# A change to a kernel

A Trainium2 kernel in raw Bass. Each change is traced through the code before it is run; then its result is given, and at the end why.

## The inputs

From the reference program:

~~~python
kernel_name = 'mk_xattn_ffn_d1_seqx_r8_4c5127'
~~~

The reference program's inputs, by name, type and shape:

~~~text
x: float32 [32, 64, 256]
ctx_2048: float32 [32, 64, 256]
L0_xattn_ln_w: float32 [256]
L0_xattn_ln_b: float32 [256]
L0_xattn_wq: float32 [2048, 256]
L0_xattn_wq_scale: float32 []
L0_xattn_q_in_scale: float32 [256]
L0_xattn_wqx: float32 [2048, 256]
L0_xattn_wqx_scale: float32 []
L0_xattn_qx_in_scale: float32 [256]
L0_xattn_wk: float32 [1024, 256]
L0_xattn_wk_scale: float32 []
L0_xattn_k_in_scale: float32 [256]
L0_xattn_wv: float32 [1024, 256]
L0_xattn_wv_scale: float32 []
L0_xattn_v_in_scale: float32 [256]
L0_xattn_w_kv_x: float32 [2048, 256]
L0_xattn_qln_w: float32 [128]
L0_xattn_qln_b: float32 [128]
L0_xattn_kln_w: float32 [128]
L0_xattn_kln_b: float32 [128]
L0_xattn_qxln_w: float32 [128]
L0_xattn_qxln_b: float32 [128]
L0_xattn_kxln_w: float32 [128]
L0_xattn_kxln_b: float32 [128]
L0_xattn_wproj: float32 [256, 4096]
L0_xattn_proj_w_scale: float32 []
L0_xattn_proj_in_scale: float32 []
L0_xattn_proj_smooth: float32 [4096]
L0_ffn_router_w: float32 [256, 8]
L0_ffn_w1: float32 [8, 256, 1024]
L0_ffn_w2: float32 [8, 512, 256]
L0_ffn_w_gate: float32 [256, 1024]
L0_ffn_w_up: float32 [256, 1024]
L0_ffn_w_down: float32 [1024, 256]
~~~

## The kernel

This version passes the check below. Parts that the changes do not touch are left out, as marked.

~~~python
from contextlib import ExitStack
import concourse.bass as bass
from concourse import mybir
F32 = mybir.dt.float32
F16 = mybir.dt.float16
BF16 = mybir.dt.bfloat16
U16 = mybir.dt.uint16
U32 = mybir.dt.uint32
I32 = mybir.dt.int32
ALU = mybir.AluOpType
ACT = mybir.ActivationFunctionType
AX = mybir.AxisListType
RADD = bass.bass_isa.ReduceOp.add
RMAX = bass.bass_isa.ReduceOp.max
P = 128
B, S, H = 32, 64, 256
T = B * S
NT = T // P
# ... lines 19 to 22 left out
BANK = 512
# ... lines 24 to 30 left out
SCALE = float(D) ** -0.5
# ... lines 32 to 35 left out
E, F, SF = 8, 512, 1024
FK = F // P
ET = (2 * T + E * (P - 1)) // P
TURN = 4
CODE = TURN + 2
# ... lines 41 to 46 stand in the diff
AC = CA / (WTOP * XS)
YU = 1 / (CA * WTOP)
# ... lines 49 to 53 left out
JQ, JQX, JK, JV = 0, 1, 2, 3
HLN_Q, HLN_QX, HLN_K, HLN_KX = 0, 1, 2, 3
# ... lines 56 to 62 stand in the diff
        def bank(name, stack=top):
            return stack.enter_context(nc.psum_tensor(name, [P, BANK], F32))
        def sem(name):
            return top.enter_context(nc.semaphore(name))
        x_sb = sb("x_sb", [P, NT, H], F32)
        col = sb("col", [P, NCOL], F32)
        ident = sb("ident", [P, P], F32)
# ... lines 70 to 78 stand in the diff
        ve3 = sb("ve3", [P, NT], F32)
        rs3 = sb("rs3", [P, NT], F32)
        EARLY = 12
        def moments(dve, tiles):
            for t in tiles:
                dve.bn_aggr(mv3[:, t, :], st3[:, t, :]).then_inc(s["mv3_done"], 1)
        def rstd3(pool, n, tiles):
            a, b = tiles.start, tiles.stop
            pool.wait_ge(s["mv3_done"], b)
            pool.tensor_scalar(ve3[:, a:b], mv3[:, a:b, 1], EPS, None, ALU.add).then_inc(s["ve3"], 1)
            pool.wait_ge(s["ve3"], n + 1)
            pool.tensor_tensor(rs3[:, a:b], ve3[:, a:b], neghalf[:, a:b], ALU.pow).then_inc(s["rs3"], 1)
        attn = top.enter_context(ExitStack())
        xq_all = sb("xq", [P, KT, 4, T], F16, attn)
        xq = [xq_all[:, :, j, :] for j in range(4)]
        w_hi = sb("w_hi", [P, KT, NG * BANK], F16, attn)
        w_lo = sb("w_lo", [P, KT, NG * BANK], F16, attn)
        ctxh = sb("ctxh", [P, KT, T], F16, attn)
        ctxl = sb("ctxl", [P, KT, T], F16, attn)
        wproj = sb("wproj", [P, KP, H], F16, attn)
        unit = sb("unit", [P, 5], F32, attn)
# ... lines 100 to 106 stand in the diff
                 "ctxh_done xh_done lnt_done raw_done proj_done norm_done tev_done sub_done sc_done pn_done "
                 "ptev_done pt_done cev_done pv_done catq_done x1_done po_done ssq_done sq_done exp_done rs_done "
                 "mx_done sum_done rc_done clip_done pool_var pool_ve pool_pw ve3 rs3 rw_in zero_set xbuf_zero "
                 "iota_done a_done ones_set before_set mv3_done n3_done xT_done t3_done router_done both_done "
# ... lines 111 to 120 stand in the diff
        def flat(ap):
            return ap.rearrange("p a b -> p (a b)")
        def row(ap, i):
            return flat(ap[:, bass.ds(i, 1), :])
        with ExitStack() as ph:
            cmat = sb("cmat", [P, P], F32, ph)
            ones = sb("ones", [P, P], F32, ph)
            cmat16 = sb("cmat16", [P, P], F16, ph)
            w16 = [sb(f"w16_{m}", [P, HC, H], F16, ph) for m in range(4)]
# ... lines 130 to 154 left out
            block = ph.enter_context(nc.Block())
# ... lines 156 to 165 left out
            def _(sp):
                sp.dma_start(col[:, :], cols).then_inc(s["cols_in"], 16)
                for c in range(4):
                    sp.dma_start(x_sb[:, 4 * c:4 * c + 4, :], x_t[:, 4 * c:4 * c + 4, :]).then_inc(s[f"x_in{c}"], 16)
                sp.wait_ge(s["w16_in1"], 16)
                sp.dma_start(cstage[:, :].rearrange("p (k t) -> p k t", k=KT), ctxT.rearrange("(k p) t -> p k t", p=P))\
                    .then_inc(s["ctx_in"], 16)
                for g in (2, 3):
                    for m in (0, 3):
                        n = wide_index(g, m)
                        sp.dma_start(w32[n][:, :, :], group_rows(g, m)).then_inc(s[f"w32_in{n}"], 16)
            @block.gpsimd
            def _(pool):
                pool.memset(cmat[:, :], -1.0 / D)
                pool.memset(ident[:, :], 0.0).then_inc(s["consts"], 1)
                pool.wait_ge(s["consts"], 1)
                pool.affine_select(out=ident[:, :], in_=ident[:, :], compare_op=ALU.not_equal, fill=1.0, base=0,
                                   pattern=[[-1, P]], channel_multiplier=1)
                pool.affine_select(out=cmat[:, :], in_=cmat[:, :], compare_op=ALU.not_equal, fill=1.0 - 1.0 / D, base=0,
                                   pattern=[[-1, P]], channel_multiplier=1).then_inc(s["consts"], 1)
                pool.memset(ones[:, :], 1.0)
                pool.memset(epsc[:, :], EPS)
                pool.memset(neghalf[:, :], -0.5).then_inc(s["consts"], 1)
                def load16(g, m):
                    pool.dma_start(w16[m][:, :, :], group_rows(g, m)).then_inc(s[f"w16_in{m}"], 16)
                for m in range(4):
                    load16(0, m)
                pool.wait_ge(s["consts"], 3)
                for c in range(NGRP):
                    at = slice(4 * c, 4 * c + 4)
                    pool.wait_ge(s["mv_done"], 4 * c + 4)
                    pool.tensor_scalar(var12[:, at], mv[:, at, 1], 1.0 + EPS, EPS * EPS, ALU.mult, ALU.add)\
                        .then_inc(s["ln_step"], 1)
                    pool.wait_ge(s["ln_step"], c + 1)
                    pool.tensor_tensor(rstd12[:, at], var12[:, at], neghalf[:, at], ALU.pow).then_inc(s["rstd_done"], 1)
                for g in range(1, NGRP):
                    for m in range(4):
                        if not wide(g, m):
                            pool.wait_ge(s["wc_done"], 4 * (g - 1) + m + 1)
                            load16(g, m)
                pool.dma_start(wproj[:, :, :], wprojT.rearrange("p (k n) -> p k n", n=H)).then_inc(s["wproj_in"], 16)
                pool.wait_ge(s["wproj_in"], 16)
            @block.vector
            def _(dve):
# ... lines 210 to 217 left out
                dve.tensor_reduce(ssum[:, :], inssq[:, :, :], axis=AX.X, op=ALU.add).then_inc(s["ssum_done"], 1)
# ... lines 219 to 248 left out
                def statistics(c):
                    dve.wait_ge(s[f"x_in{c}"], 16)
                    for t in range(4 * c, 4 * c + 4):
                        dve.bn_stats(st3[:, t, :], x_sb[:, t, :]).then_inc(s["st_done"], 1)
# ... lines 253 to 270 left out
                def quantize(g, k):
# ... lines 272 to 278 left out
                    dve.tensor_scalar(bits, bits, MAGIC, MAGIC, ALU.add, ALU.subtract).then_inc(s["xq_done"], 1)
# ... lines 280 to 327 left out
            def _(pe):
                def group(g, m):
                    if wide(g, m):
                        n = wide_index(g, m)
                        w, mat = w32[n], (ident if m == 3 else cmat)
                        pe.wait_ge(s[f"w32_in{n}"], 16)
                    else:
                        w, mat = w16[m], (ident16 if m == 3 else cmat16)
                        pe.wait_ge(s[f"w16_in{m}"], 16 * g + 16)
                    after(pe, "wlo_done", 4 * g + m - 1)
                    for k in range(KT):
                        for hd in range(HC):
                            last = pe.matmul(b_w[m % 2][k][:, hd * D:(hd + 1) * D], w[:, hd, k * P:(k + 1) * P], mat[:, :],
                                             start=True, stop=True)
                    last.then_inc(s["wc_done"], 1)
                def transposes(g):
                    pe.wait_ge(s["n2_done"], 4 * g + 4)
                    for k in range(KT):
                        after(pe, "lnt_done", 2 * (g - 1) + k + 1)
                        for t in range(4):
                            last = pe.transpose(tr[k][:, t * P:(t + 1) * P], n2[:, t, k * P:(k + 1) * P], ident[:, :])
                        last.then_inc(s["tr_done"], 1)
                pe.wait_ge(s["consts"], 3)
                pe.wait_ge(s["ssum_done"], 2)
                pe.matmul(b_sum[:, 0:4], ones[:, :], ssum[:, :], start=True, stop=True).then_inc(s["stot_done"], 1)
                pe.wait_ge(s["mats16"], 2)
                for g in range(NGRP):
                    group(g, 0)
                    group(g, 1)
                    transposes(g)
                    group(g, 2)
                    group(g, 3)
                    if g == 0:
                        pe.wait_ge(s["csum_done"], 1)
                        pe.matmul(b_sum[:, 4:6], ones[:, :], csum[:, :], start=True, stop=True).then_inc(s["ctot_done"], 1)
            @block.scalar
            def _(act):
# ... lines 365 to 373 left out
                def high(g, m):
                    gi = group_of(g, m)
                    act.wait_ge(s["wc_done"], 4 * g + m + 1)
                    for k in range(KT):
                        last = act.activation(w_hi[:, k, bass.ts(gi, BANK)], b_w[m % 2][k][:, :], ACT.Copy,
                                              scale=wscale[:, k, bass.ds(gi, 1)])
# ... lines 380 to 406 left out
        with ExitStack() as ph:
# ... lines 408 to 416 left out
            qT = sb("qT", [P, 2, GU * 2, HPG * S], F32, ph)
            v = sb("v", [P, 4, GU, D], F32, ph)
            prob = sb("prob", [P, 2, GU * 2, S], F32, ph)
            mx = sb("mx", [P, 2, GU * 2], F32, ph)
            sm = sb("sm", [P, 2, GU * 2], F32, ph)
            rc = sb("rc", [P, 2, GU * 2], F32, ph)
# ... lines 423 to 429 stand in the diff
            b_pt = bank("b_pt", ph)
# ... lines 431 to 433 left out
            block = ph.enter_context(nc.Block())
            def wide(ap, n):
                return ap.unsqueeze(2).to_broadcast([P, ap.shape[1], n])
            def run_slots(eng, steps, before_tail=None):
                def slot(i, r):
# ... lines 439 to 442 left out
                for N in range(-3, 4):
                    slot(N // 4, N % 4)
                with eng.Fori(1, NT - 1) as i:
                    for r in range(4):
                        slot(i, r)
                if before_tail is not None:
                    before_tail()
                for N in range(4 * (NT - 1), 4 * NT + 2):
# ... lines 451 to 459 stand in the diff
                sp.wait_ge(s["xbuf_zero"], 16 * ET)
            def pe_project(c):
                def step(pe, i, r):
                    n, kind, u = 4 * (4 * i + r) + c, r // 2, r % 2
                    after(pe, "raw_done", n - 1)
                    o = b_pj[c % 2][:, :]
                    at = (8 * kind + (u, 2 + 2 * u, 3 + 2 * u, 6 + u)[c]) * BANK
                    if kind == 1 and c in (0, 3):
# ... lines 468 to 491 left out
            def pe_scores(pe, i, r):
                N = 4 * i + r
# ... lines 494 to 500 left out
            def pe_probT(pe, i, r):
                N = 4 * i + r
# ... lines 503 to 507 left out
            def pe_values(pe, i, r):
                N = 4 * i + r
# ... lines 510 to 526 left out
            def act_raw(c):
                def step(act, i, r):
                    N = 4 * i + r
                    act.wait_ge(s["proj_done"], 4 * N + c + 1)
                    bk = b_pj[c % 2][:, :]
                    if c < NN:
# ... lines 533 to 536 left out
                        act.activation(raw[:, r % 2, c, :], bk, ACT.Copy).then_inc(s["raw_done"], 1)
                    else:
# ... lines 539 to 541 left out
                        act.activation(dst, bk, ACT.Copy, scale=unit[:, j:j + 1]).then_inc(s["raw_done"], 1)
                return step
            def act_tev(c):
                def step(act, i, r):
                    N, kind = 4 * i + r, r // 2
# ... lines 547 to 565 left out
            def act_ptev(act, i, r):
                N = 4 * i + r
                act.wait_ge(s["pt_done"], N + 1)
                after(act, "pv_done", N - 1)
                act.activation(flat(probT[:, r % 2, :, :]), b_pt[:, :], ACT.Copy).then_inc(s["ptev_done"], 1)
            def dve_squares(c):
                def step(dve, i, r):
# ... lines 573 to 575 left out
                    dve.tensor_reduce(ssq[:, r % 2, c, :], sq[:, (r * NN + c) % 2, :].rearrange("p (a b) -> p a b", b=D),
                                      axis=AX.X, op=ALU.add).then_inc(s["ssq_done"], 1)
                return step
            def dve_norm(c):
                def step(dve, i, r):
                    N = 4 * i + r
# ... lines 582 to 589 left out
            def dve_max(dve, i, r):
                N = 4 * i + r
                sc = b_sc[:, :].rearrange("p (a b) -> p a b", b=S)
                dve.wait_ge(s["sc_done"], N + 1)
                dve.tensor_reduce(mx[:, r % 2, :], sc, axis=AX.X, op=ALU.max).then_inc(s["mx_done"], 1)
            def dve_sub(dve, i, r):
                N = 4 * i + r
# ... lines 597 to 601 left out
            def dve_sum(dve, i, r):
                dve.wait_ge(s["exp_done"], 4 * i + r + 1)
                dve.tensor_reduce(sm[:, r % 2, :], prob[:, r % 2, :, :], axis=AX.X, op=ALU.add).then_inc(s["sum_done"], 1)
# ... lines 605 to 611 left out
            def dve_cat(dve, i, r):
                N = 4 * i + r
# ... lines 614 to 621 left out
            def dve_clip(dve, i, r):
                N = 4 * i + r
# ... lines 624 to 627 left out
            def dve_round(dve, i, r):
                dst = flat(catq[:, r % 2, :, :]).bitcast(U16)
                dve.wait_ge(s["clip_done"], 4 * i + r + 1)
                dve.tensor_scalar(dst, dst, MAGIC, MAGIC, ALU.add, ALU.subtract).then_inc(s["catq_done"], 1)
# ... lines 632 to 638 left out
            def dve_stats(dve, i, r):
                if r == 3:
                    dve.wait_ge(s["x1_done"], i + 1)
                    dve.bn_stats(row(st3, i), row(x_sb, i)).then_inc(s["st3_done"], 1)
            def pool_rstd(q):
                def step(pool, i, r):
                    N, kind = 4 * i + r, r // 2
# ... lines 646 to 654 left out
                    pool.tensor_tensor(vareps[:, r % 2, c, :], var[:, r % 2, c, :],
                                       epsc[:, 0:1].unsqueeze(2).to_broadcast(shape), ALU.add).then_inc(s["pool_ve"], 1)
                    pool.wait_ge(s["pool_ve"], e)
                    pool.tensor_tensor(root[:, r % 2, c, :], vareps[:, r % 2, c, :],
                                       neghalf[:, 0:1].unsqueeze(2).to_broadcast(shape), ALU.pow).then_inc(s["pool_pw"], 1)
# ... lines 660 to 666 left out
            def _(pe):
                run_slots(pe, [(1, pe_scores), (2, pe_transpose(0)), (3, pe_project(0)), (3, pe_project(1)), (2, pe_transpose(1)), (0, pe_probT), (-1, pe_values), (2, pe_transpose(2)), (3, pe_project(2)), (-2, pe_out), (3, pe_project(3))])
            @block.scalar
            def _(act):
                run_slots(act, [(2, act_tev(0)), (1, act_exp), (3, act_raw(0)), (3, act_raw(1)), (2, act_tev(1)), (0, act_ptev), (2, act_tev(2)), (0, act_weight_squares), (3, act_raw(2)), (3, act_raw(3))])
            @block.vector
            def _(dve):
                def early():
                    dve.wait_ge(s["st3_done"], EARLY)
                    moments(dve, range(EARLY))
                run_slots(dve, [(1, dve_max), (1, dve_sub), (2, dve_norm(1)), (2, dve_norm(2)), (3, dve_squares(0)), (3, dve_squares(1)), (1, dve_sum), (1, dve_recip), (1, dve_prob), (-1, dve_cat), (-1, dve_clip), (-1, dve_round), (3, dve_squares(2)), (3, dve_norm(0)), (-2, dve_residual), (-2, dve_stats)], early)
                dve.wait_ge(s["st3_done"], NT)
# ... lines 679 to 690 stand in the diff
        w1h = sb("w1h", [P, E, KT * 2 * F], F16, moe)
        w1l = sb("w1l", [P, E, KT * 2 * F], F16, moe)
# ... lines 693 to 699 stand in the diff
            NGT = T // BANK
            NF = SF // P
# ... lines 702 to 715 left out
            assert NT * E == P
            rw = sb("rw", [P, KT, E], F32, ph)
# ... lines 718 to 726 stand in the diff
            ntj = sb("ntj", [P, E], I32, ph)
            escan = [sb(f"escan{n}", [P, E], F32, ph) for n in range(4)]
            base = sb("base", [P, E], F32, ph)
            base2 = sb("base2", [P, E], F32, ph)
            posf = sb("posf", [P, 2, NT], F32, ph)
# ... lines 732 to 752 left out
            b_y = [bank(f"b_y{n}", ph) for n in range(4)]
            b_t3 = [b_g, b_u]
            b_lg, b_rank, b_tot, b_wt = b_y
            block = ph.enter_context(nc.Block())
            def run_slots3(eng, steps, between=None):
                def slot(g, f):
# ... lines 759 to 777 left out
            def expert_piece(g, f):
# ... lines 779 to 781 left out
                if m < 2:
                    at = slice(m * PIECE, (m + 1) * PIECE)
                    high, low = (w[:, bass.ds(e, 1), at].rearrange("p a b -> p (a b)") for w in (w1h, w1l))
                else:
                    high, low = row(w2h, e), row(w2l, e)
                return n, m, 16 * (2 * g + h) + 48, wsc[:, bass.ds(3 + 2 * e + m // 2, 1)], high, low
            @block.sync
            def _(sp):
                def load(n):
                    after(sp, "wl_done", n - 2)
                    sp.dma_start(stage[n % 3][:, :], ffw[n, :, :]).then_inc(s[f"wst_in{n % 3}"], 16)
# ... lines 793 to 824 stand in the diff
                dve.tensor_tensor(wjob[:, 3:NJ:2], wsum[:, 6:NPC:3], wsum[:, 7:NPC:3], ALU.add)
                dve.tensor_copy(wjob[:, 4:NJ:2], wsum[:, 8:NPC:3]).then_inc(s["wjob_done"], 1)
            def dve_scales_end(dve):
# ... lines 828 to 830 left out
                dve.tensor_scalar(wshift[:, :].bitcast(U32), whalf[:, :].bitcast(U32), 1, None, ALU.logical_shift_right)\
                    .then_inc(s["wsc_step"], 1)
                dve.wait_ge(s["wsc_step"], 2)
                dve.tensor_scalar(wroot[:, :].bitcast(U32), wshift[:, :].bitcast(U32), EXPONENT, None, ALU.bitwise_and)\
# ... lines 835 to 841 left out
            def dve_low(dve, piece):
                n, buf, came, scale, high, low = piece
# ... lines 844 to 846 left out
            def act_high(act, piece):
                n, buf, came, scale, high, low = piece
                act.wait_ge(s[f"wst_in{buf}"], came)
                act.activation(high, stage[buf][:, :], ACT.Copy, scale=scale).then_inc(s["wh_done"], 1)
            @block.tensor
            def _(pe):
# ... lines 853 to 860 left out
                pe.wait_ge(s["wjob_done"], 1)
# ... lines 862 to 876 left out
                def up(pe, g, f):
# ... lines 878 to 885 left out
                    last.then_inc(s["gu_done"], 1)
                def down(pe, g, f):
                    n = NF * g + f
                    pe.wait_ge(s["al_done"], n + 1)
                    if f == 0:
                        if isinstance(g, int) and g == 0:
                            pe.wait_ge(s["wl_done"], 6)
                            pe.wait_ge(s["counts_read"], 1)
# ... lines 894 to 901 left out
                def counts(f):
# ... lines 903 to 910 left out
            def _(act):
                for g in range(NGT):
                    act.wait_ge(s["n3_done"], 4 * g + 4)
                    act.activation(xn[:, 4 * g:4 * g + 4, 0:H], n3[g % 2], ACT.Copy, scale=XS).then_inc(s["xnh_done"], 1)
                    for k in range(KT):
                        act.wait_ge(s["t3_done"], 2 * g + k + 1)
                        act.activation(xh[:, k, g * BANK:(g + 1) * BANK], b_t3[g % 2][k][:, :], ACT.Copy, scale=XS)\
                            .then_inc(s["xh_done"], 1)
                        after(act, "router_done", g)
                        act.activation(xT[:, k, :], b_t3[g % 2][k][:, :], ACT.Copy).then_inc(s["xT_done"], 1)
                    if g == 0:
                        act.wait_ge(s["wsc_done"], 1)
                        act_high(act, shared_piece(0))
                        act_high(act, shared_piece(1))
                        act_high(act, shared_piece(2))
                    if g == 1:
                        act_high(act, shared_piece(3))
                    if g == 2:
                        act_high(act, shared_piece(4))
                        act_high(act, shared_piece(5))
                act.wait_ge(s["gap_done"], 1)
                act.activation(egap[:, :], gap[:, :], ACT.Exp).then_inc(s["egap_done"], 1)
                act.wait_ge(s["us_done"], 4)
                def gate(act, g, f):
                    n = NF * g + f
                    act.wait_ge(s["gu_done"], n + 1)
                    after(act, "a_done", n - 1)
                    act.activation(sg[f % 2][:, :], b_g[f % 2][:, :], ACT.Silu, scale=us[:, 0:1]).then_inc(s["sg_done"], 1)
                def weights(act, g, f):
                    if f % 4 < 3:
                        act_high(act, expert_piece(g, f))
                def high(act, g, f):
                    n = NF * g + f
                    act.wait_ge(s["a_done"], n + 1)
                    after(act, "ys_done", n - AB + 1)
                    act.activation(ah[f % AB][:, :], a32[f % 2][:, :], ACT.Copy).then_inc(s["ah_done"], 1)
                run_slots3(act, [(0, gate), (0, weights), (0, high)])
            @block.vector
            def _(dve):
                steps = [0]
                def link(ins):
                    steps[0] += 1
                    ins.then_inc(s["route_step"], 1)
                    dve.wait_ge(s["route_step"], steps[0])
# ... lines 955 to 968 left out
                for g in range(NGT):
                    dve.wait_ge(s["xnh_done"], g + 1)
                    dve.scalar_tensor_tensor(xn[:, 4 * g:4 * g + 4, H:2 * H], n3[g % 2], XS,
                                             xn[:, 4 * g:4 * g + 4, 0:H], ALU.mult, ALU.subtract).then_inc(s["xn_done"], 1)
# ... lines 973 to 1006 left out
                dve.tensor_tensor(both, hot[0], hot[1], ALU.add).then_inc(s["both_done"], 1)
# ... lines 1008 to 1013 left out
                def scores():
# ... lines 1015 to 1018 left out
                def counts():
                    dve.wait_ge(s["rank_done"], 1)
                    dve.tensor_copy(scan[0], b_tot[:, 0:NT * E].rearrange("p (a b) -> p a b", b=E))
                    dve.tensor_copy(rank, b_rank[:, 0:NT * E].rearrange("p (a b) -> p a b", b=E))\
                        .then_inc(s["counts_read"], 1)
                    dve.wait_ge(s["counts_read"], 1)
                def scans():
# ... lines 1026 to 1036 left out
                    link(dve.tensor_tensor(base[:, :], escan[3][:, :], escan[0][:, :], ALU.subtract))
                    link(dve.tensor_scalar(base2[:, :], base[:, :], float(P), None, ALU.mult))
                def rows():
                    link(dve.tensor_tensor(where, scan[4], scan[0], ALU.subtract))
                    link(dve.tensor_tensor(where2, where, rank, ALU.add))
                    link(dve.tensor_tensor(where3, where2, base2[:, :].unsqueeze(1).to_broadcast([P, NT, E]), ALU.add))
                    for j in range(2):
                        last = dve.tensor_tensor(picked[j], hot[j], where3, ALU.mult)
                    link(last)
# ... lines 1046 to 1056 stand in the diff
                    link(dve.tensor_tensor(past[:, :, :], iota_f[:, :].unsqueeze(2).to_broadcast([P, ET, E]),
                                           escan[3][:, :].unsqueeze(1).to_broadcast([P, ET, E]), ALU.is_ge))
                    link(dve.tensor_reduce(eidx[:, :], past[:, :, :], axis=AX.X, op=ALU.add))
                    dve.memset(eidx7[:, ET:ET + CODE], 0.0)
                    link(dve.tensor_scalar(eidx7[:, 0:ET], eidx[:, :], float(E - 1), None, ALU.min))
                    def digit(n):
                        return eidx7[:, n:n + ET:TURN]
                    link(dve.tensor_copy(codef[CODE - 1][:, :], digit(CODE - 1)))
                    for n in range(CODE - 2, -1, -1):
                        link(dve.scalar_tensor_tensor(codef[n][:, :], codef[n + 1][:, :], float(E), digit(n),
                                                      ALU.mult, ALU.add))
                    dve.tensor_copy(ecode[:, :], codef[0][:, :])
                    link(dve.tensor_tensor(ehot[:, :, :], iota_f[:, 0:E].unsqueeze(1).to_broadcast([P, ET, E]),
# ... lines 1070 to 1076 stand in the diff
                    dve.scalar_tensor_tensor(al[f % AB][:, :], a32[f % 2][:, :], 1.0, ah[f % AB][:, :],
                                             ALU.mult, ALU.subtract).then_inc(s["al_done"], 1)
                def product(dve, g, f):
                    n = NF * g + f
                    dve.wait_ge(s["sg_done"], n + 1)
                    after(dve, "al_done", n - 1)
# ... lines 1083 to 1087 left out
                def outputs(dve, g, f):
                    if f == NF - 1:
                        dve.wait_ge(s["ys_done"], NF * g + NF)
                        for t in range(4):
                            xi = row(x_sb, 4 * g + t)
                            dve.scalar_tensor_tensor(xi, b_y[t][:, 0:H], us[:, 2:3], xi, ALU.mult, ALU.add)\
# ... lines 1094 to 1096 left out
        normed.close()
        with ExitStack() as ph:
# ... lines 1099 to 1112 stand in the diff
            up1i = sb("up1i", [P, ET], F32, ph)
            up2 = sb("up2", [P, ET], F32, ph)
            ug = sb("ug", [P, ET], F32, ph)
# ... lines 1116 to 1121 stand in the diff
            b_x = ph.enter_context(nc.psum_tensor("b_x", [P, 2, 2 * H], F16))
            b_g = [bank(f"b_eg{n}", ph) for n in range(2)]
            b_u = [bank(f"b_eu{n}", ph) for n in range(2)]
            b_y = bank("b_ey", ph)
            block = ph.enter_context(nc.Block())
            x_rows = xbuf.rearrange("(t p) d -> p t d", p=P)
            def slots(eng, slot):
                for t in range(TURN):
                    slot(t, t % 2)
                with eng.Fori(1, NQT) as q:
                    for n in range(TURN):
                        slot(TURN * q + n, n % 2)
                for t in range(NQT * TURN, ET):
                    slot(t, t % 2)
            def exists(t):
# ... lines 1137 to 1157 stand in the diff
                def gather_T(t, n, m):
                    if m == 0:
                        pe.wait_ge(s["xg_in"], 16 * (t // TURN + 1) if isinstance(t, int) else 16 // TURN * t + 16)
                    after(pe, "gl_done", t)
                    for k in range(2 * KT):
                        last = pe.transpose(b_x[:, 0, k * P:(k + 1) * P], row(xg, t)[:, k * P:(k + 1) * P], ident16[:, :])
# ... lines 1164 to 1175 left out
                def product_T(t, n):
# ... lines 1177 to 1181 left out
                    last.then_inc(s["aT_done"], 1)
                def second(t, n, e):
                    pe.wait_ge(s["aTl_done"], t + 1)
# ... lines 1185 to 1221 left out
            def _(act):
                def high(t, n):
                    act.wait_ge(s["gT_done"], t + 1)
                    after(act, "eh_done", t - 1)
                    act.activation(gh[n][:, :], b_x[:, 0, 0:H], ACT.Copy).then_inc(s["gh_done"], 1)
                def gate(t, n):
                    act.wait_ge(s["eh_done"], t + 1)
                    act.activation(sg[n][:, :], b_g[n][:, :], ACT.Silu, scale=ug[:, bass.ds(t, 1)])\
                        .then_inc(s["esg_done"], 1)
                def split(t, n):
                    act.wait_ge(s["ea_done"], t + 1)
                    after(act, "aT_done", t - 1)
                    act.activation(ah[n][:, :], a32[n][:, :], ACT.Copy).then_inc(s["eah_done"], 1)
                def high_T(t, n):
                    act.wait_ge(s["aT_done"], t + 1)
                    after(act, "ey_done", t - 1)
# ... lines 1238 to 1244 stand in the diff
                high(1, 1)
                gate(0, 0)
                split(0, 0)
                high(2, 0)
                gate(1, 1)
                split(1, 1)
                high_T(0, 0)
                def slot(t, n):
                    if exists(t + 2):
                        gate(t + 2, n)
                    if exists(t + 3):
                        high(t + 3, 1 - n)
                    if exists(t + 2):
                        split(t + 2, n)
                    output(t, n)
                    if exists(t + 1):
                        high_T(t + 1, 1 - n)
                slots(act, slot)
            @block.vector
            def _(dve):
                for n, o in ((3, up1), (4, up2)):
                    tm = (tmp, tmp2)[n - 3]
                    pw = upow[:, n:3 + 2 * E:2].unsqueeze(1).to_broadcast([P, ET, E])
                    dve.tensor_tensor(tm[:, :, :], ehot[:, :, :], pw, ALU.mult).then_inc(s["unit_step"], 1)
                dve.wait_ge(s["unit_step"], 2)
                dve.tensor_reduce(up1[:, :], tmp[:, :, :], axis=AX.X, op=ALU.add).then_inc(s["unit_step"], 1)
                dve.tensor_reduce(up2[:, :], tmp2[:, :, :], axis=AX.X, op=ALU.add).then_inc(s["unit_step"], 1)
                dve.wait_ge(s["unit_step"], 4)
                dve.tensor_scalar(ug[:, :], up1[:, :], 1 / (WTOP * XS), None, ALU.mult)
                dve.reciprocal(up1i[:, :], up1[:, :])
                dve.tensor_tensor(uy0[:, :], up1[:, :], up1[:, :], ALU.mult).then_inc(s["unit_step"], 1)
                dve.wait_ge(s["unit_step"], 5)
                dve.tensor_scalar(uu[:, :], up1i[:, :], AC, None, ALU.mult)
                dve.scalar_tensor_tensor(uy[:, :], uy0[:, :], YU, up2[:, :], ALU.mult, ALU.mult)\
                    .then_inc(s["units_done"], 1)
                dve.wait_ge(s["units_done"], 1)
# ... lines 1281 to 1286 stand in the diff
                    dve.scalar_tensor_tensor(a32[n][:, :], b_u[n][:, :], uu[:, bass.ds(t, 1)], sg[n][:, :],
                                             ALU.mult, ALU.mult).then_inc(s["ea_done"], 1)
                def split(t, n):
                    dve.wait_ge(s["eah_done"], t + 1)
                    dve.scalar_tensor_tensor(al[n][:, :], a32[n][:, :], 1.0, ah[n][:, :], ALU.mult, ALU.subtract)\
                        .then_inc(s["eal_done"], 1)
                def low_T(t, n):
                    dve.wait_ge(s["aTh_done"], t + 1)
                    dve.tensor_copy(aTl[n][:, :], b_a[:, 1, :]).then_inc(s["aTl_done"], 1)
# ... lines 1296 to 1303 left out
                def slot(t, n):
# ... lines 1305 to 1309 left out
                        split(t + 2, n)
# ... lines 1311 to 1344 stand in the diff
    from concourse.bass_utils import run_bass_kernel_spmd as run
    def tr(a):
        return np.ascontiguousarray(np.asarray(a).T)
    def columns(name):
        return np.asarray(inputs[name]).reshape(-1, P).T
    def scalar(name):
        return np.broadcast_to(np.asarray(inputs[name]).reshape(1, 1), (P, 1))
# ... lines 1352 to 1362 left out
    arrays = {
# ... lines 1364 to 1366 left out
        "w_all": np.ascontiguousarray(w_all.reshape(-1, HC, D, H).transpose(0, 2, 1, 3)).reshape(-1, D, HC * H),
        "wprojT": np.ascontiguousarray(tr(inputs[a + "wproj"]).reshape(KP, P, H).transpose(1, 0, 2)).reshape(P, KP * H),
    }
    w1, w2, w_gate, w_up, w_down = (np.asarray(inputs["L0_ffn_" + n]) for n in ("w1", "w2", "w_gate", "w_up", "w_down"))
    def pieces(w):
        return w.reshape(-1, PIECE // w.shape[1], P, w.shape[1]).transpose(0, 2, 1, 3).reshape(-1, P, PIECE)
    experts = [part for e in range(E) for part in (pieces(w1[e]), pieces(w2[e]))]
    arrays["router_w"] = np.ascontiguousarray(inputs["L0_ffn_router_w"])
    arrays["ffw"] = np.ascontiguousarray(np.concatenate([pieces(w_gate), pieces(w_up), pieces(w_down)] + experts))
# ... lines 1376 to 1382 stand in the diff
~~~

## The check

Each version is built for the chip and then run in the instruction-level simulator with its race detector on. The run must end, and the outputs must be finite and agree with the reference within bounds. A version can fail by a data race, a semaphore race, a deadlock, NaN or inf, wrong values, a read of memory that it has not written, or a refusal by the build. The simulator fills memory that was never written with NaN and refuses most reads of bytes that still belong to an earlier tile. The race detector takes semaphore waits and drains, with what follows from them, as order. Queue order serves between TensorE's matmuls and transposes, except in the row-tile case below; on another engine it does not order a compute instruction's write after an earlier compute instruction's read, whatever the distance. It also counts as data races, when nothing orders them, two engines on one PSUM bank and 32-partition quadrant, reads included; two matmuls from different row tiles of one tiling mode into one bank and quadrant; and two Pool instructions in which different Q7 cores both read or both write the same 16 partitions, the cores being counted from each operand's start partition. A wait on an engine's compute instruction covers its earlier compute instructions. Most reads of SBUF or PSUM bytes last written under another tensor's name are refused, padding included.

## Change 1, to the kernel above

~~~diff
--- before.py
+++ after.py
@@ -41,6 +41,7 @@
 NJ = 3 + 2 * E
 PIECE = 1024
 NPC = 6 + 3 * E
+ROW = 2 * H + 4
 XS = 2.0 ** 8
 WTOP = 2.0 ** 12
 CA = 2.0 ** 5
@@ -56,7 +57,7 @@
 def build(nc, x, ctxT, cols, w_all, wprojT,
           router, ffw, out):
     x_t = x.rearrange("p (n d) -> p n d", d=H)
-    out_t = out.rearrange("p (n d) -> p n d", d=H)
+    out_t = out[0:T, :].rearrange("(n p) d -> p n d", p=P)
     with ExitStack() as top:
         def sb(name, shape, dt, stack=top):
             return stack.enter_context(nc.sbuf_tensor(name, shape, dt))
@@ -70,9 +71,7 @@
         epsc = sb("epsc", [P, 1], F32)
         neghalf = sb("neghalf", [P, NT], F32)
         ident16 = sb("ident16", [P, P], F16)
-        xbuf = nc.dram_tensor("xbuf", [ET * P, 2 * H], F16, kind="Internal").ap()
-        ybuf = nc.dram_tensor("ybuf", [2 * T + ET * P, H], F32, kind="Internal").ap()
-        home = nc.dram_tensor("home", [P * ET, 1], I32, kind="Internal").ap()
+        xbuf = nc.dram_tensor("xbuf", [ET * P, ROW // 2], U32, kind="Internal").ap()
         wsum = sb("wsum", [P, NPC], F32)
         st3 = sb("st3", [P, NT, 6], F32)
         mv3 = sb("mv3", [P, NT, 2], F32)
@@ -100,7 +99,7 @@
         unit2 = sb("unit2", [P, 5], F32, attn)
         rsm = sb("rsm", [P, KP], F32, attn)
         cout = sb("cout", [P, 1], F32, attn)
-        names = ("spare_done spare_set goes_in xg_in aT_done aTh_done aTl_done wst_in1 wst_in0 cscaled w16_in0 "
+        names = ("share_set xg_in aT_done aTh_done aTl_done wst_in1 wst_in0 cscaled w16_in0 "
                  "w16_in1 w16_in2 w16_in3 w32_in0 w32_in1 w32_in2 w32_in3 mats16 wproj_in cols_in wc_done consts ctx_in "
                  "y_done q16_done xq_done wlo_done whi_done "
                  "small_done st_done t_done ssum_done stot_done sstep sinv_done wsq4_done csum_done ctot_done wscale_done n2_done tr_done ctx_step "
@@ -111,10 +110,9 @@
                  "rank_done xl_done gap_done egap_done route_step st3_done xn_done xnh_done scattered wl_done "
                  "wsc_step wsc_done wh_done al_done x2_done us_done sg_done ah_done ys_done "
                  "gu_done ysb_done gT_done y_out gl_done ea_done eh_done eal_done ey_done gh_done esg_done "
-                 "eah_done units_done unit_step sum_a sum_b out_done counts_read ctx_2048 pos_done wjob_done "
+                 "eah_done units_done unit_step x_out counts_read ctx_2048 pos_done wjob_done "
                  "wsq_done wtot_done nst_in wst_in2 x ln_step mv_done rstd_done x_in0 x_in1 x_in2 x_in3").split()
         s = {n: sem(n) for n in names}
-        back_in = [sem(f"back_in{c}") for c in range(NT // 2)]
         def after(eng, name, count):
             if not (isinstance(count, int) and count <= 0):
                 eng.wait_ge(s[name], count)
@@ -423,7 +421,7 @@
             probT = sb("probT", [P, 2, GU, P], F32, ph)
             cat16 = sb("cat16", [P, GU * HPG, P], BF16, ph)
             catq = sb("catq", [P, 2, GU * HPG, P], F16, ph)
-            zero = sb("zero", [P, 2 * H], F16, ph)
+            zero = sb("zero", [P, ROW], F16, ph)
             nst = sb("nst", [P, PIECE], F32, ph)
             b_pj = [bank(f"b_pj{n}", ph) for n in range(2)]
             b_tr = bank("b_tr", ph)
@@ -451,9 +449,9 @@
                     slot(N // 4, N % 4)
             @block.sync
             def _(sp):
-                sp.wait_ge(s["zero_set"], 1)
+                sp.wait_ge(s["zero_set"], 2)
                 with sp.Fori(0, ET) as t:
-                    sp.dma_start(xbuf[bass.ts(t, P), :], zero[:, :]).then_inc(s["xbuf_zero"], 16)
+                    sp.dma_start(xbuf[bass.ts(t, P), :], zero[:, :].bitcast(U32)).then_inc(s["xbuf_zero"], 16)
                 for n in range(NPC):
                     after(sp, "wsq_done", n)
                     sp.dma_start(nst[:, :], ffw[n, :, :]).then_inc(s["nst_in"], 16)
@@ -679,12 +677,14 @@
             @block.gpsimd
             def _(pool):
                 pool.memset(zero[:, :], 0.0).then_inc(s["zero_set"], 1)
+                pool.wait_ge(s["zero_set"], 1)
+                pool.iota(zero[:, 2 * H:2 * H + 2].bitcast(I32), pattern=[[0, 1]], base=T, channel_multiplier=1)\
+                    .then_inc(s["zero_set"], 1)
                 run_slots(pool, [(3, pool_rstd(0)), (3, pool_rstd(1))])
                 rstd3(pool, 0, range(EARLY))
         attn.close()
         moe = top.enter_context(ExitStack())
         pos = sb("pos", [P, 2, NT], U32, moe)
-        score = sb("score", [P, 2, NT], F32, moe)
         ecode = sb("ecode", [P, -(-ET // TURN)], I32, moe)
         ehot = sb("ehot", [P, ET, E], F32, moe)
         upow = sb("upow", [P, 3 + 2 * E], F32, moe)
@@ -693,7 +693,7 @@
         w2h = sb("w2h", [P, E, FK * H], F16, moe)
         w2l = sb("w2l", [P, E, FK * H], F16, moe)
         normed = moe.enter_context(ExitStack())
-        xn = sb("xn", [P, NT, 2 * H], F16, normed)
+        xn = sb("xn", [P, NT, ROW], F16, normed)
         xh = sb("xh", [P, KT, T], F16, normed)
         xl = sb("xl", [P, KT, T], F16, normed)
         with ExitStack() as ph:
@@ -718,9 +718,9 @@
             top8 = sb("top8", [P, NT, 8], F32, ph)
             idx8 = sb("idx8", [P, NT, 8], U32, ph)
             idxf = sb("idxf", [P, NT, 2], F32, ph)
-            plow, ptile, hpos = (sb(n, [P, 2, NT], U32, ph) for n in ("plow", "ptile", "hpos"))
-            own = sb("own", [P, 2, NT], I32, ph)
-            spare = sb("spare", [P, ET], I32, ph)
+            score = sb("score", [P, 2, NT], F32, ph)
+            own = xn[:, :, 2 * H:2 * H + 2].bitcast(I32)
+            share = xn[:, :, 2 * H + 2:ROW].bitcast(F32)
             iota_i = sb("iota_i", [P, ET], I32, ph)
             iota_f = sb("iota_f", [P, ET], F32, ph)
             nti = sb("nti", [P, E], I32, ph)
@@ -793,32 +793,29 @@
                 for n in range(3):
                     load(n)
                 sp.dma_start(rw[:, :, :], router.rearrange("(k p) e -> p k e", p=P)).then_inc(s["rw_in"], 16)
-                sp.wait_ge(s["spare_done"], 1)
-                sp.dma_start(home.rearrange("(p t) o -> p (t o)", p=P), spare[:, :]).then_inc(s["spare_set"], 16)
                 for n in range(3, NPC):
                     load(n)
             @block.gpsimd
             def _(pool):
                 pool.memset(ones, 1.0).then_inc(s["ones_set"], 1)
                 rstd3(pool, 1, range(EARLY, NT))
-                pool.iota(spare[:, :], pattern=[[P, ET]], base=2 * T, channel_multiplier=1).then_inc(s["spare_done"], 1)
-                pool.iota(own[:, :, :], pattern=[[1, 2], [2 * P, NT]], base=0, channel_multiplier=2)
+                pool.iota(own, pattern=[[P, NT], [0, 1]], base=0, channel_multiplier=1)
                 pool.iota(iota_i[:, :], pattern=[[1, ET]], base=0, channel_multiplier=0).then_inc(s["iota_done"], 1)
                 pool.wait_ge(s["ones_set"], 1)
                 pool.affine_select(out=before, in_=ones, compare_op=ALU.is_gt, fill=0.0, base=0,
                                    pattern=[[1, P]], channel_multiplier=-1).then_inc(s["before_set"], 1)
                 pool.wait_ge(s["before_set"], 1)
                 pool.wait_ge(s["pos_done"], 1)
-                pool.wait_ge(s["spare_set"], 16)
-                for t in range(NT):
-                    for slot in range(2):
+                for slot in range(2):
+                    after(pool, "scattered", 16 * NT * slot)
+                    pool.tensor_copy(share, score[:, slot, :].unsqueeze(2)).then_inc(s["share_set"], 1)
+                    pool.wait_ge(s["share_set"], slot + 1)
+                    for t in range(NT):
+                        pool.wait_ge(s["gu_done"], (NT * slot + t) // 2 + 3)
                         pool.indirect_dma_start(xbuf[:, :],
                                                 bass.IndirectOffsetOnAxis(ap=pos[:, slot, t:t + 1], axis=0),
-                                                xn[:, t, :], None).then_inc(s["scattered"], 16)
-                        pool.indirect_dma_start(home[:, :],
-                                                bass.IndirectOffsetOnAxis(ap=hpos[:, slot, t:t + 1], axis=0),
-                                                own[:, slot, t:t + 1], None).then_inc(s["scattered"], 16)
-                pool.wait_ge(s["scattered"], 16 * 4 * NT)
+                                                xn[:, t, :].bitcast(U32), None).then_inc(s["scattered"], 16)
+                pool.wait_ge(s["scattered"], 16 * 2 * NT)
             def dve_scales(dve):
                 dve.wait_ge(s["wsq_done"], NPC)
                 dve.tensor_tensor(wjob[:, 0:3], wsum[:, 0:6:2], wsum[:, 1:6:2], ALU.add)
@@ -1046,11 +1043,7 @@
                     for j in range(2):
                         last = dve.tensor_reduce(posf[:, j, :], picked[j], axis=AX.X, op=ALU.add)
                     link(last)
-                    link(dve.tensor_copy(pos[:, :, :], posf[:, :, :]))
-                    dve.tensor_scalar(plow[:, :, :], pos[:, :, :], P - 1, None, ALU.bitwise_and)
-                    link(dve.tensor_scalar(ptile[:, :, :], pos[:, :, :], 7, None, ALU.logical_shift_right))
-                    dve.scalar_tensor_tensor(hpos[:, :, :], plow[:, :, :], float(ET), ptile[:, :, :], ALU.mult, ALU.add)\
-                        .then_inc(s["pos_done"], 1)
+                    dve.tensor_copy(pos[:, :, :], posf[:, :, :]).then_inc(s["pos_done"], 1)
                     dve.wait_ge(s["pos_done"], 1)
                 def tiles():
                     past = ehot
@@ -1070,7 +1063,7 @@
                                            eidx7[:, 0:ET].unsqueeze(2).to_broadcast([P, ET, E]), ALU.is_equal))
                 def routing(f):
                     if f < 5:
-                        (counts, scans, rows, scores, tiles)[f]()
+                        (counts, scores, scans, rows, tiles)[f]()
                 def low(dve, g, f):
                     n = NF * g + f
                     dve.wait_ge(s["ah_done"], n + 1)
@@ -1099,14 +1092,13 @@
             NQT = ET // TURN
             REST = ET - NQT * TURN
             assert REST >= 3 and TURN % 2 == 0
-            xg = sb("xg", [P, ET, 2 * H], F16, ph)
+            xg = sb("xg", [P, ET, ROW], F16, ph)
             gh = [sb(f"gh{n}", [P, KT * P], F16, ph) for n in range(2)]
             gl = [sb(f"gl{n}", [P, KT * P], F16, ph) for n in range(2)]
             sg = [sb(f"esg{n}", [P, BANK], F32, ph) for n in range(2)]
             a32 = [sb(f"ea{n}", [P, BANK], F32, ph) for n in range(2)]
             ah = [sb(f"eah{n}", [P, BANK], F16, ph) for n in range(2)]
             al = [sb(f"eal{n}", [P, BANK], F16, ph) for n in range(2)]
-            goes = sb("goes", [P, ET], I32, ph)
             tmp = sb("tmp", [P, ET, E], F32, ph)
             tmp2 = sb("tmp2", [P, ET, E], F32, ph)
             up1 = sb("up1", [P, ET], F32, ph)
@@ -1116,6 +1108,7 @@
             uu = sb("uu", [P, ET], F32, ph)
             uy0 = sb("uy0", [P, ET], F32, ph)
             uy = sb("uy", [P, ET], F32, ph)
+            uys = sb("uys", [P, ET], F32, ph)
             aTh = [sb(f"aTh{n}", [P, FK * P], F16, ph) for n in range(2)]
             aTl = [sb(f"aTl{n}", [P, FK * P], F16, ph) for n in range(2)]
             b_a = ph.enter_context(nc.psum_tensor("b_a", [P, 2, FK * P], F16))
@@ -1137,21 +1130,22 @@
                 return not isinstance(t, int) or t < ET
             @block.sync
             def _(sp):
-                sp.dma_start(xg[:, 0:TURN, :], x_rows[:, 0:TURN, :]).then_inc(s["xg_in"], 16)
-                sp.dma_start(goes[:, :], home.rearrange("(p t) o -> p (t o)", p=P)).then_inc(s["goes_in"], 16)
+                sp.dma_start(xg[:, 0:TURN, :].bitcast(U32), x_rows[:, 0:TURN, :]).then_inc(s["xg_in"], 16)
+                sp.dma_start(out_t, x_sb[:, :, :]).then_inc(s["x_out"], 16)
                 with sp.Fori(1, NQT) as q:
                     sp.wait_ge(s["xg_in"], 16 * q)
-                    sp.dma_start(xg[:, bass.ds(TURN * q, TURN), :], x_rows[:, bass.ds(TURN * q, TURN), :])\
+                    sp.dma_start(xg[:, bass.ds(TURN * q, TURN), :].bitcast(U32), x_rows[:, bass.ds(TURN * q, TURN), :])\
                         .then_inc(s["xg_in"], 16)
                 sp.wait_ge(s["xg_in"], 16 * NQT)
-                sp.dma_start(xg[:, NQT * TURN:ET, :], x_rows[:, NQT * TURN:ET, :]).then_inc(s["xg_in"], 16)
+                sp.dma_start(xg[:, NQT * TURN:ET, :].bitcast(U32), x_rows[:, NQT * TURN:ET, :]).then_inc(s["xg_in"], 16)
             @block.gpsimd
             def _(pool):
-                pool.wait_ge(s["goes_in"], 16)
+                pool.wait_ge(s["x_out"], 16)
                 for t in range(ET):
                     pool.wait_ge(s["ysb_done"], t + 1)
-                    pool.indirect_dma_start(ybuf[:, :], bass.IndirectOffsetOnAxis(ap=goes[:, t:t + 1], axis=0),
-                                            xg[:, t, :].bitcast(F32), None).then_inc(s["y_out"], 16)
+                    after(pool, "y_out", 16 * t)
+                    pool.indirect_dma_start(out[:, :], bass.IndirectOffsetOnAxis(ap=xg[:, t, 2 * H:2 * H + 2].bitcast(I32), axis=0),
+                                            xg[:, t, 0:2 * H].bitcast(F32), None, compute_op=ALU.add).then_inc(s["y_out"], 16)
                 pool.wait_ge(s["y_out"], 16 * ET)
             @block.tensor
             def _(pe):
@@ -1238,7 +1232,7 @@
                     act.activation(aTh[n][:, :], b_a[:, 0, :], ACT.Copy).then_inc(s["aTh_done"], 1)
                 def output(t, n):
                     act.wait_ge(s["ey_done"], t + 1)
-                    act.activation(row(xg, t).bitcast(F32), b_y[:, 0:H], ACT.Copy, scale=uy[:, bass.ds(t, 1)])\
+                    act.activation(row(xg, t)[:, 0:2 * H].bitcast(F32), b_y[:, 0:H], ACT.Copy, scale=uys[:, bass.ds(t, 1)])\
                         .then_inc(s["ysb_done"], 1)
                 act.wait_ge(s["units_done"], 1)
                 high(0, 0)
@@ -1281,6 +1275,8 @@
                 def low(t, n):
                     dve.wait_ge(s["gh_done"], t + 1)
                     dve.tensor_copy(gl[n][:, :], b_x[:, 0, H:2 * H]).then_inc(s["gl_done"], 1)
+                    dve.tensor_tensor(uys[:, bass.ds(t, 1)], uy[:, bass.ds(t, 1)],
+                                      row(xg, t)[:, 2 * H + 2:ROW].bitcast(F32), ALU.mult)
                 def product(t, n):
                     dve.wait_ge(s["esg_done"], t + 1)
                     after(dve, "eal_done", t - 1)
@@ -1311,34 +1307,6 @@
                     if exists(t + 1):
                         low_T(t + 1, 1 - n)
                 slots(dve, slot)
-        with ExitStack() as ph:
-            CT = 2
-            back = sb("back", [P, NT, 2, H], F32, ph)
-            y_t = ybuf[0:2 * T, :].rearrange("(n p s) d -> p n s d", p=P, s=2)
-            block = ph.enter_context(nc.Block())
-            @block.sync
-            def _(sp):
-                for c in range(NT // CT):
-                    sp.dma_start(back[:, c * CT:(c + 1) * CT, :, :], y_t[:, c * CT:(c + 1) * CT, :, :])\
-                        .then_inc(back_in[c], 16)
-            @block.vector
-            def _(dve):
-                for c in range(NT // CT):
-                    dve.wait_ge(back_in[c], 16)
-                    for t in range(c * CT, (c + 1) * CT):
-                        dve.scalar_tensor_tensor(back[:, t, 0, :], back[:, t, 0, :], score[:, 0, t:t + 1], x_sb[:, t, :],
-                                                 ALU.mult, ALU.add).then_inc(s["sum_a"], 1)
-                    for t in range(c * CT, (c + 1) * CT):
-                        dve.wait_ge(s["sum_a"], t + 1)
-                        dve.scalar_tensor_tensor(x_sb[:, t, :], back[:, t, 1, :], score[:, 1, t:t + 1], back[:, t, 0, :],
-                                                 ALU.mult, ALU.add).then_inc(s["sum_b"], 1)
-            @block.scalar
-            def _(act):
-                for c in range(NT // CT):
-                    act.wait_ge(s["sum_b"], CT * (c + 1))
-                    act.dma_start(out_t[:, c * CT:(c + 1) * CT, :], x_sb[:, c * CT:(c + 1) * CT, :])\
-                        .then_inc(s["out_done"], 16)
-                act.wait_ge(s["out_done"], 16 * (NT // CT))
 def kernel(**inputs):
     import numpy as np
     import concourse.bacc as bacc
@@ -1376,7 +1344,7 @@
     nc = bacc.Bacc("TRN2", target_bir_lowering=False, num_devices=1)
     args = [nc.dram_tensor(f"in_{n}", v.shape, mybir.dt.from_np(v.dtype), kind="ExternalInput").ap()
             for n, v in arrays.items()]
-    out = nc.dram_tensor("out_0", (P, NT * H), F32, kind="ExternalOutput").ap()
+    out = nc.dram_tensor("out_0", (T + P, H), F32, kind="ExternalOutput").ap()
     build(nc, *args, out)
     r = run(nc, [{f"in_{n}": v for n, v in arrays.items()}], core_ids=[0])
-    return np.ascontiguousarray(r.results[0]["out_0"].reshape(P, NT, H).transpose(1, 0, 2)).reshape(B, S, H)
+    return np.ascontiguousarray(r.results[0]["out_0"][:T]).reshape(B, S, H)
~~~

### Trace

1. Hunks in order.
- `ROW = 516` fp16 elements, 1032 bytes.
- `out_t` views rows 0..2047 of `out` as `(n p) d`.
- `xbuf` becomes U32 `[ET*P, 258]`; `ybuf` and `home` go.
- Semaphores: `share_set` and `x_out` come; `spare_*`, `goes_in`, `sum_a`, `sum_b`, `out_done`, `back_in` go.
- `zero` widens to `ROW`; SP waits for `zero_set` 2; Pool adds an iota into `zero[:, 512:514]`.
- `score` moves from the `moe` stack to the routing phase.
- `xn` widens; `own` and `share` are views of its tail.
- The scatter loop runs slot by slot, with a copy into `share` and waits on `gu_done`.
- `pos_done` moves to the `pos` copy; the routing order becomes counts, scores, scans, rows, tiles.
- `xg` widens; `goes` goes; `uys` is new.
- SP copies `x_sb` to `out_t`; Pool scatter-adds `xg` rows into `out`.
- `output` scales by `uys`; DVE `low` writes `uys`.
- The final phase goes; `out` is `(T + P, H)`.

2. Constants. T = 2048, NT = 16, ET = (4096 + 1016) // 128 = 39, NQT = 9, REST = 3, NGT = 4, NF = 8. The row pitch 1032 is a multiple of 4. The index sits at byte 1024 and the share at byte 1028, so both 4-byte views are aligned.

3. `zero`. The memset raises `zero_set` to 1, Pool waits for 1, and the iota writes T + p and raises it to 2. SP waits for 2 before its 39 DMAs. Unused `xbuf` rows therefore hold zero data, index 2048 + p and share 0.0. The Pool wait orders the two writes.

4. `own`. The iota with `pattern=[[P, NT], [0, 1]]` gives 128t + p, the row of token (n = t, p) in `out_t`. It has no increment of its own. Pool later waits on `before_set` 1, raised by its own later `affine_select`, which covers the iota before any scatter is issued. ACT and DVE write `xn` columns 0..511 only, disjoint from the tail.

5. `score` and `share`. Is `score` complete when Pool copies it? `scores` now runs at f = 1 and `rows` at f = 3. `pos_done` rides on a later DVE instruction, and `pool.wait_ge(s["pos_done"], 1)` covers the earlier ones. The body of `scores` is left out.
Slot 0: `after` with count 0 is skipped, the copy raises `share_set` to 1, Pool waits for 1, and 16 scatters follow. Slot 1: Pool waits for `scattered` 256. Only 16 DMAs have been issued, so 256 means all have finished reading `xn`, and the overwrite of `share` is ordered. The last wait is 512, which equals 32 × 16.

6. `gu_done` waits. Slot 0 needs 3 at t = 0 and 10 at t = 15; slot 1 needs 11 at t = 0 and 31 // 2 + 3 = 18 at t = 15. `up` supplies NGT × NF = 32 increments. No printed PE, ACT or DVE line of this phase waits on `scattered` or `share_set`, so no cycle forms.

7. The `out` copy. `sp.dma_start(out_t, x_sb)` runs in a new block after the phase that last wrote `x_sb`. `pool.wait_ge(s["x_out"], 16)` precedes the first add. Trip 0 skips the `y_out` wait, trip 1 waits for 16, trip 38 waits for 608, and the end wait is 624. One add is in flight at a time, as the Trainium skill's page "DMA: Bandwidth & Descriptors" requires of accumulating DMAs on the same bytes. The issuing engine is Pool, the one that may accumulate.

8. Unique indices. A tile belongs to one expert and a token's two picks differ, so real tokens are unique in a tile. Padding rows use 2048 + p, one per partition, also unique and below 2176.

9. `uys`, and the read of the share. `low(t)` increments `gl_done` on the copy and then issues `dve.tensor_tensor(uys[...], uy[...], row(xg, t)[:, 514:516])` with no increment.
- The read of `xg` tile t follows `gh_done` t + 1, `gT_done` t + 1 and PE's `xg_in` wait, so the tile has landed.
- `uy` is covered by `dve.wait_ge(s["units_done"], 1)`.
- ACT reads `uys[t]` after `ey_done` t + 1. `second(t)` waits for `aTl_done` t + 1, raised by DVE's `low_T(t)`. That instruction depends, through `aTh_done`, `aT_done` and the first matmuls, on `gl` of tile t, so it stands after `low(t)` in the DVE stream. A wait on it covers the `uys` write.
- `output` writes columns 0..511 of the tile, disjoint from the share and the index.
- Pool's read of the index follows `ysb_done` t + 1, which is downstream of the same `xg_in` wait.
These accesses are ordered.

10. Scaling. The old sum was x + score0·y0 + score1·y1. The new one adds (uy·share)·b_y twice onto x, the same value up to rounding. In padding rows share is 0.0 and `b_y` comes from zero inputs, so the addend is 0.

11. Who writes `out` rows 2048..2175? The destination of the add is `out[:, :]`, all 2176 rows. The only plain write is `out_t = out[0:T, :]`. No printed line writes rows T..T+127, and the version before the change wrote `out` only in the removed phase, with another shape. An accumulating DMA reads its destination before writing it, as the same DMA page states.
Are padding rows certain? 39 × 128 = 4992 rows against 2T = 4096 assignments leaves 896 padding rows for any routing. Each carries index 2048 + p from step 3, so the adds read never-written rows of `out` on every schedule. The simulator holds NaN there, and NaN + 0 is NaN, written back into `out_0`. In the old code the spare rows of `ybuf` took plain writes and were never read.
The host keeps `[:T]`, so the returned array is finite. The read itself happens inside the run. Whether an unwritten DRAM read is reported as such or as a NaN, the Trainium skill does not say.

12. Space and removed waits. `xg` grows by 39 × 8 = 312 bytes and `uys` takes the 156 bytes of `goes`; `xn` grows by 128 bytes while five index tiles go. The removed phase held `goes_in`, `back_in`, `sum_a`, `sum_b` and `out_done` waits; completion of `out` now rests on `x_out` 16 and `y_out` 624, both awaited by Pool.

13. Weighing. The semaphore counts, ordering and alignment close in steps 2 to 9. A build refusal of the strided index view or of `compute_op` is not shown by any printed line. The fault of step 11 is certain: the first expert tile with padding makes the accumulate read rows of `out` that the kernel never wrote. The forecast is a read of unwritten memory, with NaN on the way as the next likeliest report, and a pass only if that read goes unreported because the host slice drops those rows.

Verdict before the run: it reads memory that it has not written, or goes out of bounds (chance of passing: 40 in 100).

### Result

The version passed the check. It also gave the right result on a Trainium2 chip.

## Why change 1 passed

A near version produced NaN or inf:

~~~text
NonfiniteError: xn has 2 nan elements, 0.0030281007751937986%
~~~

From that version to this one (the hunks that bear on the fault; one other is left out):

~~~diff
--- before.py
+++ after.py
@@ -72,5 +72,5 @@
         neghalf = sb("neghalf", [P, NT], F32)
         ident16 = sb("ident16", [P, P], F16)
-        xbuf = nc.dram_tensor("xbuf", [ET * P, ROW], F16, kind="Internal").ap()
+        xbuf = nc.dram_tensor("xbuf", [ET * P, ROW // 2], U32, kind="Internal").ap()
         wsum = sb("wsum", [P, NPC], F32)
         st3 = sb("st3", [P, NT, 6], F32)
@@ -452,5 +452,5 @@
                 sp.wait_ge(s["zero_set"], 2)
                 with sp.Fori(0, ET) as t:
-                    sp.dma_start(xbuf[bass.ts(t, P), :], zero[:, :]).then_inc(s["xbuf_zero"], 16)
+                    sp.dma_start(xbuf[bass.ts(t, P), :], zero[:, :].bitcast(U32)).then_inc(s["xbuf_zero"], 16)
                 for n in range(NPC):
                     after(sp, "wsq_done", n)
@@ -815,5 +815,5 @@
                         pool.indirect_dma_start(xbuf[:, :],
                                                 bass.IndirectOffsetOnAxis(ap=pos[:, slot, t:t + 1], axis=0),
-                                                xn[:, t, :], None).then_inc(s["scattered"], 16)
+                                                xn[:, t, :].bitcast(U32), None).then_inc(s["scattered"], 16)
                 pool.wait_ge(s["scattered"], 16 * 2 * NT)
             def dve_scales(dve):
@@ -1131,12 +1131,12 @@
             @block.sync
             def _(sp):
-                sp.dma_start(xg[:, 0:TURN, :], x_rows[:, 0:TURN, :]).then_inc(s["xg_in"], 16)
+                sp.dma_start(xg[:, 0:TURN, :].bitcast(U32), x_rows[:, 0:TURN, :]).then_inc(s["xg_in"], 16)
                 sp.dma_start(out_t, x_sb[:, :, :]).then_inc(s["x_out"], 16)
                 with sp.Fori(1, NQT) as q:
                     sp.wait_ge(s["xg_in"], 16 * q)
-                    sp.dma_start(xg[:, bass.ds(TURN * q, TURN), :], x_rows[:, bass.ds(TURN * q, TURN), :])\
+                    sp.dma_start(xg[:, bass.ds(TURN * q, TURN), :].bitcast(U32), x_rows[:, bass.ds(TURN * q, TURN), :])\
                         .then_inc(s["xg_in"], 16)
                 sp.wait_ge(s["xg_in"], 16 * NQT)
-                sp.dma_start(xg[:, NQT * TURN:ET, :], x_rows[:, NQT * TURN:ET, :]).then_inc(s["xg_in"], 16)
+                sp.dma_start(xg[:, NQT * TURN:ET, :].bitcast(U32), x_rows[:, NQT * TURN:ET, :]).then_inc(s["xg_in"], 16)
             @block.gpsimd
             def _(pool):
~~~

The fragile place is the row tail: each 516-element fp16 row of `xn` now carries an int32 `own` and an fp32 `share`. The line that keeps it right is the scatter source `xn[:, t, :].bitcast(U32)`.

The near version moved `xn[:, t, :]` as F16. Its message gives 2 NaN at 0.0030281 %, which is 2 of 66048 = 128 × 516, one scatter source. An unwritten tail column would be 128 elements or more. The index halves (below 2048, and 0) and the high half of a share up to 1.0 are finite as fp16. The low half of `share` is arbitrary mantissa, and about 1 pattern in 32 reads as fp16 NaN, so those are likely the two elements.

The rule follows from the message's element count and from the repair: the simulator checks for non-finite values under the dtype that the access names. As U32 the same bytes hold no NaN. `zero` and `xg` follow `xbuf` to U32 because the Trainium skill's page "DMA: Bandwidth & Descriptors" allows a dtype cast only on GpSimd DMAs, and SP issues those DMAs. The transposes read `xg` columns 0..511 only. The F16 form on a chip: not run.

The adds also read `out` rows 2048..2175, which no printed line writes first. `[:T]` drops those rows, and nothing else reads them.

The trace in hindsight. Step 11 went wrong. Its counts hold (4992 − 4096 = 896 padding rows, index 2048 + p), and the passing version does make that read. But "The simulator holds NaN there, and NaN + 0 is NaN" was assumed for an `ExternalOutput` tensor, and step 13 called the fault "certain" after step 11 had admitted that the reporting was unknown. The run reported neither an unwritten read nor a NaN; what those rows held is not shown. The printed `out_0"][:T]` and the shape `(T + P, H)` showed that the rows are a sink that feeds nothing.

No step visited the reason for `.bitcast(U32)`. Step 1 listed "`xbuf` becomes U32" and step 2 tested only alignment, never how `share` reads as fp16. The numbers of steps 2 to 10 and 12 recount correctly. Step 12 misplaces one wait: `pool.wait_ge(s["goes_in"], 16)` stood in the expert phase's Pool block, not in the removed phase, which held only the `back_in`, `sum_a`, `sum_b` and `out_done` waits; the forecast does not rest on it.

To carry over. When a change packs int32 or fp32 fields into the tail of an fp16 row, check that every read spanning the whole row uses an integer view, since the low half of an fp32 can read as fp16 NaN. An accumulating scatter into spare output rows that the host slices off went unreported here, so follow where such rows go before ranking that read as a certain failure.
